# A change to a kernel

A Trainium2 kernel in Tile for eight cores. Each change is traced through the code before it is run; then its result is given, and at the end why.

## The reference

~~~python
import numpy as np
import jax
import jax.numpy as jnp
def _softmax(x, axis=-1):
    return jax.nn.softmax(x, axis=axis)
def _gelu(x):
    return jax.nn.gelu(x, approximate=True)
def _silu(x):
    return jax.nn.silu(x)
def _sigmoid(x):
    return jax.nn.sigmoid(x)
def _layernorm(x, axis=-1, eps=1e-5):
    m = jnp.mean(x, axis=axis, keepdims=True)
    v = jnp.var(x, axis=axis, keepdims=True)
    return (x - m) / jnp.sqrt(v + eps)
def _scatter_add(tgt, idx, src, axis=0):
    return tgt.at[idx].add(src)
def _segment_sum(src, seg, n):
    return jax.ops.segment_sum(src, seg, n)
kernel_name = 'mk_conv_attn_hybrid_d2_conv_nchw128_cc7736'
def setup_float32(seed: int = 0):
    np.random.seed(seed)
    _w = jnp.asarray
    def _rec_inputs():
        import jax
        import jax.numpy as jnp
        _gk = jax.random.key(0)
        x = -0.0002928 + 1 * jax.random.normal(jax.random.fold_in(_gk, 1), (32, 128, 32, 32), jnp.float32)
        return x
    x = _rec_inputs()
    def _L0_conv_setup():
        import jax, jax.numpy as jnp
        import numpy as np
        PAD = 1
        key = jax.random.key(0)
        k1, k2, k3 = jax.random.split(key, 3)
        N, C, F, H, W, HH, WW = (32, 128, 128, 32, 32, 3, 3)
        x = jax.random.normal(k1, (N, C, H, W), dtype=jnp.float32)
        weight = jax.random.normal(k2, (F, C, HH, WW), dtype=jnp.float32) * 0.05
        bias = jax.random.normal(k3, (F,), dtype=jnp.float32) * 0.05
        return {'x': x, 'weight': weight, 'bias': bias}
    _L0_conv_all = _L0_conv_setup()
    _L0_conv_in = {k: v for k, v in _L0_conv_all.items() if k in ('weight', 'bias', )}
    del _L0_conv_all
    def _L1_attn_setup():
        import jax, jax.numpy as jnp
        import numpy as np
        SCALE = 0.1
        TEMP = 0.5
        EPS = 1e-06
        key = jax.random.key(0)
        k1, = jax.random.split(key, 1)
        x = jax.random.normal(k1, (4, 4096, 128), dtype=jnp.float32)
        ln_weight = jnp.ones((128,), dtype=jnp.float32)
        ln_bias = jnp.zeros((128,), dtype=jnp.float32)
        return {'x': x, 'ln_weight': ln_weight, 'ln_bias': ln_bias}
    _L1_attn_all = _L1_attn_setup()
    _L1_attn_in = {k: v for k, v in _L1_attn_all.items() if k in ('ln_weight', 'ln_bias', )}
    del _L1_attn_all
    def _L1_ffn_setup():
        import jax, jax.numpy as jnp
        import numpy as np
        B, N, D, C, E, K = (8, 8192, 128, 128, 8, 2)
        key = jax.random.key(0)
        k0, k1, k2 = jax.random.split(key, 3)
        x = jax.random.normal(k0, (B, N, D), dtype=jnp.float32)
        router_w = jax.random.normal(k1, (D, E), dtype=jnp.float32) * 0.05
        router_b = jnp.zeros((E,), dtype=jnp.float32)
        expert_w = jax.random.normal(k2, (E, D, C), dtype=jnp.float32) * (1.0 / np.sqrt(D))
        expert_b = jnp.zeros((E, C), dtype=jnp.float32)
        return {'x': x, 'router_w': router_w, 'router_b': router_b, 'expert_w': expert_w, 'expert_b': expert_b}
    _L1_ffn_all = _L1_ffn_setup()
    _L1_ffn_in = {k: v for k, v in _L1_ffn_all.items() if k in ('router_w', 'router_b', 'expert_w', 'expert_b', )}
    del _L1_ffn_all
    return {
        "x": x,
        "L0_conv_weight": _L0_conv_in["weight"],
        "L0_conv_bias": _L0_conv_in["bias"],
        "L1_attn_ln_weight": _L1_attn_in["ln_weight"],
        "L1_attn_ln_bias": _L1_attn_in["ln_bias"],
        "L1_ffn_router_w": _L1_ffn_in["router_w"],
        "L1_ffn_router_b": _L1_ffn_in["router_b"],
        "L1_ffn_expert_w": _L1_ffn_in["expert_w"],
        "L1_ffn_expert_b": _L1_ffn_in["expert_b"],
    }
def reference_float32(x, L0_conv_weight, L0_conv_bias, L1_attn_ln_weight, L1_attn_ln_bias, L1_ffn_router_w, L1_ffn_router_b, L1_ffn_expert_w, L1_ffn_expert_b):
    import jax
    import jax.numpy as jnp
    def _L0_conv_ref(x, weight, bias):
        import jax, jax.numpy as jnp
        import numpy as np
        PAD = 1
        N, C, H, W = x.shape
        F, _, HH, WW = weight.shape
        pad = PAD
        out_H = H - HH + 1 + 2 * pad
        out_W = W - WW + 1 + 2 * pad
        HHH = max(out_H, HH)
        WWW = max(out_W, WW)
        init_H = H + 2 * pad + HHH - 1
        init_W = W + 2 * pad + WWW - 1
        xp = jnp.pad(x, ((0, 0), (0, 0), (pad, init_H - pad - H), (pad, init_W - pad - W)))
        wp = jnp.pad(weight, ((0, 0), (0, 0), (0, init_H - HH), (0, init_W - WW)))
        xf = jnp.fft.rfft2(xp)
        wf = jnp.fft.rfft2(wp)
        of = jnp.einsum('nchw,fchw->nfhw', xf, jnp.conj(wf))
        out = jnp.fft.irfft2(of, s=(init_H, init_W))[..., :out_H, :out_W]
        return out + bias[None, :, None, None]
    def _L1_attn_ref(x, ln_weight, ln_bias):
        import jax, jax.numpy as jnp
        import numpy as np
        SCALE = 0.1
        TEMP = 0.5
        EPS = 1e-06
        xn = x / jnp.maximum(jnp.linalg.norm(x, axis=-1, keepdims=True), 1e-12)
        sim = jnp.einsum('bnd,bmd->bnm', xn, xn) / TEMP
        sim = jax.nn.softmax(sim, axis=-1)
        sim = sim + jax.nn.softmax(sim, axis=-2)
        x_neg = jnp.einsum('bnm,bmd->bnd', sim, x)
        y = x - SCALE * x_neg
        mu = jnp.mean(y, axis=-1, keepdims=True)
        var = jnp.mean((y - mu) ** 2, axis=-1, keepdims=True)
        out = (y - mu) / jnp.sqrt(var + EPS) * ln_weight + ln_bias
        return out
    def _L1_ffn_ref(x, router_w, router_b, expert_w, expert_b):
        import jax, jax.numpy as jnp
        import numpy as np
        B, N, D, C, E, K = (8, 8192, 128, 128, 8, 2)
        router_probs = jax.nn.softmax(x @ router_w + router_b, axis=-1)
        top_p, top_i = jax.lax.top_k(router_probs, K)
        top_p = top_p / jnp.sum(top_p, axis=-1, keepdims=True)
        expert_out = jnp.einsum('bnd,edc->bnec', x, expert_w) + expert_b
        gathered = jnp.take_along_axis(expert_out, top_i[..., None], axis=2)
        return jnp.einsum('bnk,bnkc->bnc', top_p, gathered)
    def _gn(v, G=32, eps=1e-5):
        B_, C_, H_, W_ = v.shape
        g = v.reshape(B_, G, C_ // G, H_, W_)
        m = jnp.mean(g, axis=(2, 3, 4), keepdims=True)
        s = jnp.var(g, axis=(2, 3, 4), keepdims=True)
        return ((g - m) / jnp.sqrt(s + eps)).reshape(v.shape)
    def _ln_c(v, eps=1e-6):
        m = jnp.mean(v, axis=1, keepdims=True)
        s = jnp.var(v, axis=1, keepdims=True)
        return (v - m) / jnp.sqrt(s + eps)
    def _ln_t(v, eps=1e-5):
        m = jnp.mean(v, axis=-1, keepdims=True)
        s = jnp.var(v, axis=-1, keepdims=True)
        return (v - m) / jnp.sqrt(s + eps)
    def _to_tokens(v):
        B_, C_, H_, W_ = v.shape
        return v.reshape(B_, C_, H_ * W_).transpose(0, 2, 1)
    def _from_tokens(t, like):
        B_, C_, H_, W_ = like.shape
        return t.transpose(0, 2, 1).reshape(B_, C_, H_, W_)
    x = x + _L0_conv_ref(_gn(x), L0_conv_weight, L0_conv_bias)
    t = _to_tokens(x)
    t = t + _L1_attn_ref(_ln_t(t), L1_attn_ln_weight, L1_attn_ln_bias)
    t = t + _L1_ffn_ref(_ln_t(t), L1_ffn_router_w, L1_ffn_router_b, L1_ffn_expert_w, L1_ffn_expert_b)
    x = _from_tokens(t, x)
    return x
_drawn_inputs = setup_float32
def setup_float32(seed=0):
    import zlib
    import numpy as np
    out = dict(_drawn_inputs(seed))
    spreads = {'L1_attn_ln_weight': (1.0, 0.2),
     'L1_attn_ln_bias': (0.0, 0.1),
     'L1_ffn_router_b': (0.0, 0.1),
     'L1_ffn_expert_b': (0.0, 0.342)}
    factors = {}
    for name, (base, spread) in spreads.items():
        noise = np.random.default_rng([zlib.crc32(name.encode()), seed]).standard_normal(out[name].shape)
        drawn = base * np.exp(spread * noise) if base else spread * noise
        out[name] = jnp.asarray(drawn.astype(out[name].dtype))
    for name, factor in factors.items():
        out[name] = (out[name] * factor).astype(out[name].dtype)
    return out
def setup_inputs():
    return {k: jnp.asarray(v).astype(jnp.bfloat16) for k, v in setup_float32(0).items()}
def reference(**inputs):
    out = reference_float32(**{k: v.astype(jnp.float32) for k, v in inputs.items()})
    return jax.tree.map(lambda v: v.astype(jnp.bfloat16), out)
~~~

## The kernel

This version passes the check below.

~~~python
import math
from contextlib import nullcontext
from concourse import bass, mybir
from concourse.libnrt import CoreAddress, get_dma_mask_from_physical
from concourse.masks import make_identity
from concourse.replica_groups import logical_to_physical_core_id
ACTF = mybir.ActivationFunctionType
ALU = mybir.AluOpType
AX = mybir.AxisListType
F32 = mybir.dt.float32
BF16 = mybir.dt.bfloat16
LN2 = math.log(2.0)
PSB = {"S": 2, "pa": 3, "m": 1}
def input_shard_spec():
    return {"x": (("core_a", "core_b", "hbm"), None, None, None)}
def kernel(tc, ins, outs):
    nc = tc.nc
    PE, ACT, DVE, POOL, SP = nc.tensor, nc.scalar, nc.vector, nc.gpsimd, nc.sync
    NI = 4
    out = outs[0]
    out_v = out[:, :, :, :].rearrange("(r i) c h w -> i c r (h w)", i=NI)
    def bc(ap, shape):
        return ap.broadcast_to(shape)
    with (
        tc.sbuf_pool(name="const", bufs=1) as cp,
        tc.sbuf_pool(name="big", bufs=2) as bp,
        tc.sbuf_pool(name="mid", bufs=2) as mp,
        tc.sbuf_pool(name="small", bufs=3) as sp,
        tc.tile_pool(name="dram", bufs=4, space=bass.MemoryType.DRAM) as dp,
        tc.psum_pool(name="ps", bufs=1) as pp,
    ):
        ACT.preload_act_table_set("natural_log_exp_and_others")
        xr = cp.tile([128, NI, 1024], BF16, name="xr")
        def load_x(i):
            SP.dma_start(out=xr[:, i, :], in_=ins["x"][i].rearrange("c h w -> c (h w)"))
        load_x(0)
        wf = cp.tile([128, 128, 9], BF16, name="wf")
        ACT.dma_start(out=wf[:], in_=ins["L0_conv_weight"][:, :, :, :].rearrange("f c i j -> f c (i j)"))
        ident = cp.tile([128, 128], BF16, name="ident")
        make_identity(nc, ident[:])
        grp = cp.tile([128, 128], F32, name="grp")
        POOL.memset(grp[:], 0.25)
        g3 = grp[:].rearrange("p (a b) -> p a b", b=4)
        POOL.affine_select(out=g3, in_=g3, compare_op=ALU.is_ge, fill=0.0, base=0, pattern=[[-4, 32], [0, 4]], channel_multiplier=1)
        POOL.affine_select(out=g3, in_=g3, compare_op=ALU.is_ge, fill=0.0, base=3, pattern=[[4, 32], [0, 4]], channel_multiplier=-1)
        cbias = {}
        for v in (1e-5, 18 * LN2, 1e-6):
            t = cp.tile([128, 1], F32, name="c%d" % len(cbias))
            POOL.memset(t[:], float(v))
            cbias[v] = t
        xps = []
        for k in range(2):
            t = cp.tile([128, 3, 34, 32], BF16, name="xp%d" % k)
            DVE.memset(t[:, :, 0, :], 0.0)
            DVE.memset(t[:, :, 33, :], 0.0)
            DVE.memset(t[:, 0, :, 0:1], 0.0)
            DVE.memset(t[:, 2, :, 31:32], 0.0)
            xps.append(t)
        rows = {}
        for nm, key, n in (("cb", "L0_conv_bias", 128), ("lw", "L1_attn_ln_weight", 128), ("lb", "L1_attn_ln_bias", 128), ("rb", "L1_ffn_router_b", 8)):
            t = cp.tile([128, n], BF16, name=nm)
            ACT.dma_start(out=t[:], in_=ins[key][:].unsqueeze(0).broadcast_to([128, n]))
            rows[nm] = t
        for i in range(1, NI):
            load_x(i)
        we = cp.tile([128, 8, 128], BF16, name="we")
        ACT.dma_start(out=we[:], in_=ins["L1_ffn_expert_w"][:, :, :].rearrange("e d c -> d e c"))
        rw = cp.tile([128, 8], BF16, name="rw")
        ACT.dma_start(out=rw[:], in_=ins["L1_ffn_router_w"][:, :])
        evs = [cp.tile([128, 7, 512], BF16, name="ev%d" % k) for k in range(4)]
        gcount = [0]
        st = [dict(parts=[]) for _ in range(NI)]
        def group_norm(imgs, on_act):
            n, nm = len(imgs), imgs[0]
            mv = sp.tile([128, n, 2], F32, name="mv%d" % nm, bufs=1)
            for k, i in enumerate(imgs):
                if on_act:
                    junk = mp.tile([128, 1024], BF16, name="junk", tag="xn", bufs=1)
                    ACT.activation(junk[:], xr[:, i, :], ACTF.Identity, scale=1.0 / 1024, accum_out=mv[:, k, 0:1])
                    ACT.activation(junk[:], xr[:, i, :], ACTF.Square, scale=1.0 / 32, accum_out=mv[:, k, 1:2])
                else:
                    gs = sp.tile([128, 2, 6], F32, name="gs%d" % nm, bufs=1)
                    for h in range(2):
                        DVE.bn_stats(out=gs[:, h, :], in_=xr[:, i, 512 * h : 512 * h + 512])
                    DVE.bn_aggr(out=mv[:, k, :], in_=gs[:].rearrange("p a b -> p (a b)"))
                    DVE.scalar_tensor_tensor(out=mv[:, k, 1:2], in0=mv[:, k, 0:1], scalar=mv[:, k, 0:1], in1=mv[:, k, 1:2], op0=ALU.mult, op1=ALU.add)
            yield
            pg = pp.tile([128, n, 2], F32, name="pg", tag="m", bufs=1)
            PE.matmul(pg[:].rearrange("p a b -> p (a b)"), grp[:], mv[:].rearrange("p a b -> p (a b)"))
            gm = sp.tile([128, n, 2], F32, name="gm%d" % nm, bufs=1)
            DVE.tensor_copy(out=gm[:], in_=pg[:])
            gv = sp.tile([128, n], F32, name="gv%d" % nm, bufs=1)
            DVE.tensor_tensor(out=gv[:], in0=gm[:, :, 0], in1=gm[:, :, 0], op=ALU.mult)
            DVE.tensor_tensor(out=gv[:], in0=gm[:, :, 1], in1=gv[:], op=ALU.subtract)
            gl = sp.tile([128, n], F32, name="gl%d" % nm, bufs=1)
            ACT.activation(gl[:], gv[:], ACTF.Ln, bias=cbias[1e-5][:])
            gr = sp.tile([128, n], F32, name="gr%d" % nm, bufs=1)
            ACT.activation(gr[:], gl[:], ACTF.Exp, scale=-0.5)
            gb = sp.tile([128, n], F32, name="gb%d" % nm, bufs=1)
            DVE.scalar_tensor_tensor(out=gb[:], in0=gm[:, :, 0], scalar=-1.0, in1=gr[:], op0=ALU.mult, op1=ALU.mult)
            for k, i in enumerate(imgs):
                st[i].update(gsc=gr[:, k : k + 1], gbi=gb[:, k : k + 1])
        def ln_stats(src, n, pre):
            bs = sp.tile([128, n, 6], F32, name=pre + "bs")
            mv = sp.tile([128, n, 2], F32, name=pre + "mv")
            for b in range(n):
                DVE.bn_stats(out=bs[:, b, :], in_=src[:, b, :])
                DVE.bn_aggr(out=mv[:, b, :], in_=bs[:, b, :])
            return mv
        def rstd_of(mv, n, eps, pre):
            lv = sp.tile([128, n], F32, name=pre + "lv")
            ACT.activation(lv[:], mv[:, :, 1], ACTF.Ln, bias=cbias[eps][:])
            r = sp.tile([128, n], F32, name=pre + "r")
            ACT.activation(r[:], lv[:], ACTF.Exp, scale=-0.5)
            return r
        def a_conv(i):
            d = st[i]
            xp = xps[i % 2]
            x3 = xr[:, i, :].rearrange("p (h w) -> p h w", w=32)
            for eng, j, o0, i0, n in ((DVE, 1, 0, 0, 32), (POOL, 0, 1, 0, 31), (DVE, 2, 0, 1, 31)):
                d["xl" + eng.engine.name] = eng.tensor_scalar(out=xp[:, j, 1:33, o0 : o0 + n], in0=x3[:, :, i0 : i0 + n], scalar1=d["gsc"], scalar2=d["gbi"], op0=ALU.mult, op1=ALU.add)
            t = mp.tile([128, 8, 128], F32, name="t", bufs=3)
            bs = sp.tile([128, 8, 6], F32, name="abs")
            mv = sp.tile([128, 8, 2], F32, name="amv")
            d.update(t=t, mv=mv)
            for h in range(0, 8, 2):
                pc = pp.tile([128, 2, 128], F32, name="pc", tag="pa", bufs=3)
                for k in range(2):
                    b = h + k
                    PE.matmul(pc[:, k, :], xr[:, i, 128 * b : 128 * b + 128], ident[:], start=True, stop=False)
                    for tap in (1, 4, 7, 2, 5, 8, 0, 3, 6):
                        ti, tj = divmod(tap, 3)
                        PE.matmul(pc[:, k, :], xp[:, tj, 4 * b + ti : 4 * b + ti + 4, :].rearrange("p a b -> p (a b)"), w["wt"][:, tap, :], start=False, stop=(tap == 6))
                    if k == 0:
                        yield
                DVE.tensor_tensor(out=t[:, h : h + 2, :], in0=pc[:], in1=bc(rows["cb"][:].unsqueeze(1), [128, 2, 128]), op=ALU.add)
                for b in range(h, h + 2):
                    DVE.bn_stats(out=bs[:, b, :], in_=t[:, b, :])
                    DVE.bn_aggr(out=mv[:, b, :], in_=bs[:, b, :])
                yield
        def a_chain(i):
            d = st[i]
            t, mv = d["t"], d["mv"]
            lv = sp.tile([128, 2, 8], F32, name="alv")
            DVE.tensor_scalar(out=lv[:, 0, :], in0=mv[:, :, 1], scalar1=1e-5, scalar2=None, op0=ALU.add)
            DVE.scalar_tensor_tensor(out=lv[:, 1, :], in0=lv[:, 0, :], scalar=1e-24 / 128, in1=mv[:, :, 1], op0=ALU.mult, op1=ALU.max)
            lq = sp.tile([128, 2, 8], F32, name="alq")
            ACT.activation(lq[:], lv[:], ACTF.Ln, scale=2.0**36)
            rs = sp.tile([128, 2, 8], F32, name="ars")
            ACT.activation(rs[:], lq[:], ACTF.Exp, scale=-0.5, bias=cbias[18 * LN2][:])
            rstd, xs = rs[:, 0, :], rs[:, 1, :]
            nmu = sp.tile([128, 8], F32, name="nmu")
            DVE.tensor_scalar(out=nmu[:], in0=mv[:, :, 0], scalar1=-1.0, scalar2=None, op0=ALU.mult)
            xb = sp.tile([128, 8], F32, name="xb")
            DVE.tensor_tensor(out=xb[:], in0=nmu[:], in1=xs, op=ALU.mult)
            xn = mp.tile([128, 8, 128], BF16, name="xn", bufs=1)
            z = mp.tile([128, 8, 128], BF16, name="z")
            zab = mp.tile([128, 8, 2, 128], BF16, name="zab")
            for b in range(5, 8):
                ACT.activation(xn[:, b, :], t[:, b, :], ACTF.Identity, scale=xs[:, b : b + 1], bias=xb[:, b : b + 1])
            for b in range(5):
                DVE.tensor_scalar(out=xn[:, b, :], in0=t[:, b, :], scalar1=mv[:, b, 0:1], scalar2=xs[:, b : b + 1], op0=ALU.subtract, op1=ALU.mult)
            nM = sp.tile([128, 8], F32, name="nM")
            DVE.tensor_tensor(out=nM[:], in0=xs, in1=xs, op=ALU.mult)
            DVE.scalar_tensor_tensor(out=nM[:], in0=nM[:], scalar=-2.0, in1=mv[:, :, 1], op0=ALU.mult, op1=ALU.mult)
            eM = sp.tile([128, 2, 8], F32, name="eM")
            ACT.activation(eM[:, 0, :], nM[:], ACTF.Exp, scale=-1.0)
            ACT.activation(eM[:, 1, :], nM[:], ACTF.Exp, scale=1.0)
            rA = sp.tile([128, 8], F32, name="rA")
            DVE.tensor_tensor(out=rA[:], in0=rstd, in1=eM[:, 0, :], op=ALU.mult)
            for b in range(8):
                POOL.tensor_scalar(out=z[:, b, :], in0=t[:, b, :], scalar1=nmu[:, b : b + 1], scalar2=rstd[:, b : b + 1], op0=ALU.add, op1=ALU.mult)
            for b in range(8):
                if i == 0:
                    DVE.tensor_scalar(out=zab[:, b, 0, :], in0=z[:, b, :], scalar1=eM[:, 0, b : b + 1], scalar2=None, op0=ALU.mult)
                    continue
                POOL.tensor_scalar(out=zab[:, b, 0, :], in0=t[:, b, :], scalar1=nmu[:, b : b + 1], scalar2=rA[:, b : b + 1], op0=ALU.add, op1=ALU.mult)
            POOL.tensor_tensor(out=t[:], in0=t[:], in1=bc(rows["lb"][:].unsqueeze(1), [128, 8, 128]), op=ALU.add)
            yield
            pt = pp.tile([128, 8, 128], BF16, name="pt", tag="S", bufs=2)
            for b in range(8):
                PE.transpose(pt[:, b, :], xn[:, b, :], ident[:])
            xnT = mp.tile([128, 1024], BF16, name="xnT")
            ACT.copy(xnT[:], pt[:].rearrange("p a b -> p (a b)"))
            d.update(xnT=xnT, nM=nM, eM=eM, z=z, zab=zab, tb=t)
        def stage_b(i):
            d = st[i]
            E = bp.tile([128, 8, 1024], BF16, name="E")
            rsum = sp.tile([128, 8], F32, name="rsum")
            ri = sp.tile([128, 8], F32, name="ri")
            xnT = d["xnT"]
            for m in range(8):
                ps = pp.tile([128, 1024], F32, name="ps", tag="S", bufs=2)
                for h in range(2):
                    PE.matmul(ps[:, 512 * h : 512 * h + 512], xnT[:, 128 * m : 128 * m + 128], xnT[:, 512 * h : 512 * h + 512])
                ACT.activation(E[:, m, :], ps[:], ACTF.Exp, scale=2.0 / 128, bias=d["nM"][:, m : m + 1], accum_out=rsum[:, m : m + 1])
                if m % 2 == 1:
                    DVE.reciprocal(out=ri[:, m - 1 : m + 1], in_=rsum[:, m - 1 : m + 1])
                    for b in (m - 1, m):
                        DVE.tensor_scalar(out=d["zab"][:, b, 1, :], in0=d["z"][:, b, :], scalar1=ri[:, b : b + 1], scalar2=-0.1, op0=ALU.mult, op1=ALU.mult)
                if m < 7:
                    yield
            sA = sp.tile([128, 8], F32, name="sA")
            DVE.scalar_tensor_tensor(out=sA[:], in0=ri[:], scalar=-0.1, in1=d["eM"][:, 1, :], op0=ALU.mult, op1=ALU.mult)
            d.update(E=E, sA=sA)
        def c_av(i, b0, n):
            d = st[i]
            E, z, zab, sA = d["E"], d["z"], d["zab"], d["sA"]
            u = mp.tile([128, n, 128], F32, name="u%d" % n, tag="u", bufs=2)
            y = mp.tile([128, n, 128], F32, name="y%d" % n, tag="y", bufs=3)
            bs = sp.tile([128, n, 6], F32, name="cbs%d" % n)
            mv = sp.tile([128, n, 2], F32, name="cmv%d" % n)
            for p in range(n // 2):
                pa = pp.tile([128, 2, 2, 128], F32, name="pa", tag="pa", bufs=3)
                for k in range(2):
                    q = 2 * p + k
                    nb = b0 + q
                    for m in range(8):
                        PE.matmul(pa[:, k].rearrange("p a b -> p (a b)"), E[:, m, 128 * nb : 128 * nb + 128], zab[:, m].rearrange("p a b -> p (a b)"), start=(m == 0), stop=False)
                    PE.matmul(pa[:, k, 1, :], ident[:], z[:, nb, :], start=False, stop=True)
                    if k == 0:
                        yield
                for k in range(2):
                    q = 2 * p + k
                    ACT.activation(u[:, q, :], pa[:, k, 0, :], ACTF.Copy, scale=sA[:, b0 + q : b0 + q + 1])
                yl = DVE.tensor_tensor(out=y[:, 2 * p : 2 * p + 2, :], in0=pa[:, :, 1, :], in1=u[:, 2 * p : 2 * p + 2, :], op=ALU.add)
                for q in (2 * p, 2 * p + 1):
                    DVE.bn_stats(out=bs[:, q, :], in_=y[:, q, :])
                    DVE.bn_aggr(out=mv[:, q, :], in_=bs[:, q, :])
                if p < n // 2 - 1:
                    yield
            d["parts"].append(dict(b0=b0, n=n, y=y, mv=mv))
            d["yl"] = yl
        def c_chain(i, part, dma=True):
            d = st[i]
            pd = d["parts"][part]
            b0, n, y, mv = pd["b0"], pd["n"], pd["y"], pd["mv"]
            r2 = rstd_of(mv, n, 1e-6, "c%d" % n)
            nb2 = sp.tile([128, n], F32, name="nb2%d" % n)
            DVE.scalar_tensor_tensor(out=nb2[:], in0=mv[:, :, 0], scalar=-1.0, in1=r2[:], op0=ALU.mult, op1=ALU.mult)
            o = mp.tile([128, n, 128], BF16, name="o%d" % n, tag="o", bufs=2)
            t2b = mp.tile([128, n, 128], BF16, name="t2b%d" % n, tag="t2b", bufs=2)
            bs = sp.tile([128, n, 6], F32, name="ebs%d" % n)
            mv3 = sp.tile([128, n, 2], F32, name="emv%d" % n)
            nw = min(n, 4)
            for h in range(n // nw):
                sl = slice(nw * h, nw * h + nw)
                for b in range(nw * h, nw * h + nw):
                    if b % 2:
                        POOL.tensor_scalar(out=o[:, b, :], in0=y[:, b, :], scalar1=r2[:, b : b + 1], scalar2=nb2[:, b : b + 1], op0=ALU.mult, op1=ALU.add)
                    else:
                        ACT.activation(o[:, b, :], y[:, b, :], ACTF.Identity, scale=r2[:, b : b + 1], bias=nb2[:, b : b + 1])
                DVE.tensor_tensor(out=o[:, sl, :], in0=o[:, sl, :], in1=bc(rows["lw"][:].unsqueeze(1), [128, nw, 128]), op=ALU.mult)
                DVE.tensor_tensor(out=t2b[:, sl, :], in0=o[:, sl, :], in1=d["tb"][:, b0 + nw * h : b0 + nw * h + nw, :], op=ALU.add)
                for b in range(nw * h, nw * h + nw):
                    DVE.bn_stats(out=bs[:, b, :], in_=t2b[:, b, :])
                    pd["cl"] = DVE.bn_aggr(out=mv3[:, b, :], in_=bs[:, b, :])
            r3 = rstd_of(mv3, n, 1e-5, "e%d" % n)
            yield
            pt = pp.tile([128, n, 128], BF16, name="pt2", tag="m", bufs=1)
            for b in range(n):
                PE.transpose(pt[:, b, :], t2b[:, b, :], ident[:])
            t2T = mp.tile([128, n, 128], BF16, name="t2T%d" % n, tag="t2T", bufs=4)
            ACT.copy(t2T[:], pt[:])
            yield
            pl = pp.tile([128, n, 8], F32, name="pl", tag="m", bufs=1)
            for b in range(n):
                PE.matmul(pl[:, b, :], t2T[:, b, :], w["rwh"][:], start=True, stop=False)
                PE.matmul(pl[:, b, :], t2T[:, b, :], w["rwl"][:], start=False, stop=True)
            S8 = [128, n, 8]
            r3b = bc(r3[:].unsqueeze(2), S8)
            l = sp.tile(S8, F32, name="l%d" % n)
            for b in range(n):
                DVE.scalar_tensor_tensor(out=l[:, b, :], in0=pl[:, b, :], scalar=r3[:, b : b + 1], in1=w["rbt"][:], op0=ALU.mult, op1=ALU.add)
            mx = sp.tile(S8, F32, name="mx%d" % n)
            for b in range(n):
                DVE.max(out=mx[:, b, :], in_=l[:, b, :])
            dl = sp.tile([128, n, 9], F32, name="dl%d" % n)
            DVE.tensor_tensor(out=dl[:, :, 0:8], in0=l[:], in1=bc(mx[:, :, 0:1], S8), op=ALU.subtract)
            DVE.tensor_tensor(out=dl[:, :, 8:9], in0=mx[:, :, 1:2], in1=mx[:, :, 0:1], op=ALU.subtract)
            el = sp.tile([128, n, 9], F32, name="el%d" % n)
            ACT.activation(el[:], dl[:], ACTF.Exp)
            k1 = sp.tile(S8, F32, name="k1%d" % n)
            DVE.tensor_tensor(out=k1[:], in0=l[:], in1=bc(mx[:, :, 1:2], S8), op=ALU.is_ge)
            den = sp.tile([128, n, 1], F32, name="den%d" % n)
            DVE.tensor_scalar(out=den[:], in0=el[:, :, 8:9], scalar1=1.0, scalar2=None, op0=ALU.add)
            DVE.reciprocal(out=den[:], in_=den[:])
            DVE.tensor_tensor(out=k1[:], in0=k1[:], in1=el[:, :, 0:8], op=ALU.mult)
            g = sp.tile([128, 2, 8, 8], BF16, name="g%d" % n, bufs=2)
            if n < 8:
                POOL.memset(g[:], 0.0)
            DVE.tensor_tensor(out=k1[:], in0=k1[:], in1=bc(den[:], S8), op=ALU.mult)
            DVE.tensor_tensor(out=g[:, 0, :n, :], in0=k1[:], in1=r3b, op=ALU.mult)
            DVE.tensor_copy(out=g[:, 1, :n, :], in_=k1[:])
            pd.update(g=g, t2T=t2T, dma=dma)
            yield
            pgt = pp.tile([128, 128], BF16, name="pgt", tag="m", bufs=1)
            PE.transpose(pgt[:], g[:].rearrange("p a b e -> p (a b e)"), ident[:])
            gT = sp.tile([128, 128], BF16, name="gT")
            gl = DVE.tensor_copy(out=gT[:], in_=pgt[:])
            gbc = None
            if dma:
                gbc = bp.tile([128, 8, n, 128], BF16, name="gbc%d" % n, tag="gbc", bufs=4)
                gd = dp.tile([8, n, 128], BF16, name="gd%d" % n)
                SP.dma_start(out=gd[:, :, :].rearrange("e b t -> b e t"), in_=gT[0 : 8 * n, :])
                for h in range(2):
                    gl = SP.dma_start(out=gbc[:, 4 * h : 4 * h + 4].rearrange("p a b t -> p (a b t)"), in_=gd[4 * h : 4 * h + 4, :, :].rearrange("e b t -> (e b t)").unsqueeze(0).broadcast_to([128, 4 * n * 128]))
            pd.update(gT=gT, gbc=gbc, gl=gl)
        def gather(ev, ob, N):
            with tc.collective(replica_groups=[list(range(8))], shared_outs=[ev[:]], sems=1, alternate_barrier_sems=True) as cc:
                for arm in tc.SwitchCoreId([mybir.EngineType.Pool], n=256):
                    r = arm.logical % 8
                    base = arm.logical - r
                    phys = [logical_to_physical_core_id(base + k, arm.node_id_4) for k in range(8)]
                    masks = [get_dma_mask_from_physical(phys[k], phys[0]) for k in range(8)]
                    if r == 0:
                        cc.wait_entry_barrier(synchronizes=[ev[:]])
                        cc.wait_inc(cc.sems[0], sum(bin(m).count("1") for m in masks[1:]), acquire=[ev[:]], expected_ns=4000)
                    else:
                        dst = CoreAddress.from_physical(phys[0])
                        cc.remote_dma(ev[:, r - 1, :N], ob[:], remote_sem=cc.sems[0], pid=dst.pnc, routing_id=dst.rid, dma_engine_mask=masks[r])
        def experts(pf, t2T, gT, zs, nb, b0, es):
            if 0 in es:
                PE.matmul(pf[:], ident[:], t2T, start=True, stop=False, skip_group_check=True)
                for k in range(nb):
                    PE.matmul(pf[:, 128 * k : 128 * k + 128], w["bsel"][:, b0 + k, :], gT[:], start=False, stop=False, skip_group_check=True)
            for e in es:
                PE.matmul(pf[:], w["wec"][:, e, :], zs[:, e, :], start=False, stop=(e == 7), skip_group_check=True)
        def send(ob, N):
            ev = evs[gcount[0] % len(evs)]
            gcount[0] += 1
            gather(ev, ob, N)
            return ev
        def put(i, c0, N, ob, ev):
            SP.dma_start(out=out_v[i][:, 0, c0 : c0 + N], in_=ob[:])
            SP.dma_start(out=out_v[i][:, 1:8, c0 : c0 + N], in_=ev[:, :, :N])
        def stage_d(i, part, after, npool):
            pd = st[i]["parts"][part]
            gb = pd["gbc"][:].rearrange("p e b t -> p e (b t)")
            t2T = pd["t2T"][:].rearrange("p a b -> p (a b)")
            N = 512
            with tc.issue_after(after().ins):
                for e in range(0, 8 - npool, 2):
                    k = min(2, 8 - npool - e)
                    DVE.tensor_tensor(out=gb[:, e : e + k, :], in0=bc(t2T.unsqueeze(1), [128, k, N]), in1=gb[:, e : e + k, :], op=ALU.mult)
            for e in range(8 - npool, 8):
                POOL.tensor_tensor(out=gb[:, e, :], in0=t2T, in1=gb[:, e, :], op=ALU.mult)
            yield
            pf = pp.tile([128, N], F32, name="pf", tag="pa", bufs=3)
            experts(pf, t2T, pd["gT"], gb, 4, 0, range(8))
            ob = mp.tile([128, N], BF16, name="ob", tag="ob", bufs=4)
            ACT.copy(ob[:], pf[:])
            ev = send(ob, N)
            yield
            put(i, 128 * pd["b0"], N, ob, ev)
        def stage_e(i, part, b0, nb):
            pd = st[i]["parts"][part]
            N = 128 * nb
            g = pd["g"]
            t2T = pd["t2T"][:, b0 : b0 + nb, :].rearrange("p a b -> p (a b)")
            zs = bp.tile([128, 8, N], BF16, name="zs%d" % N, tag="gbc", bufs=4)
            q = 512 // N
            t2q = bc(t2T.unsqueeze(1), [128, q, N])
            def gates(e):
                pb = pp.tile([128, 2, q, N], F32, name="pb%d" % N, tag="S", bufs=2)
                for k in range(2 * q):
                    for b in range(nb):
                        PE.matmul(pb[:, k // q, k % q, 128 * b : 128 * b + 128], bc(g[:, 0, b0 + b, e + k : e + k + 1], [128, 128]), ident[:])
                DVE.tensor_tensor(out=zs[:, e : e + q, :], in0=pb[:, 0], in1=t2q, op=ALU.mult)
                z1 = zs[:, e + q : e + 2 * q, :]
                ACT.copy(z1, pb[:, 1])
                DVE.tensor_tensor(out=z1, in0=t2q, in1=z1, op=ALU.mult)
            gates(0)
            gates(2 * q)
            yield
            pf = pp.tile([128, N], F32, name="pf%d" % N, tag="pa", bufs=3)
            experts(pf, t2T, pd["gT"], zs, nb, b0, range(2 * q))
            if q == 1:
                gates(4)
                experts(pf, t2T, pd["gT"], zs, nb, b0, (2, 3))
                gates(6)
                experts(pf, t2T, pd["gT"], zs, nb, b0, (4, 5))
                experts(pf, t2T, pd["gT"], zs, nb, b0, (6, 7))
            else:
                experts(pf, t2T, pd["gT"], zs, nb, b0, (4, 5, 6, 7))
            ob = mp.tile([128, N], BF16, name="ob%d" % N, tag="ob", bufs=4)
            ACT.copy(ob[:], pf[:])
            ev = send(ob, N)
            yield
            put(i, 128 * (pd["b0"] + b0), N, ob, ev)
        def conv_weights():
            wt = cp.tile([128, 9, 128], BF16, name="wt")
            for t0 in range(0, 9, 8):
                n = min(8, 9 - t0)
                pw = pp.tile([128, 8, 128], BF16, name="pw", tag="S", bufs=2)
                for k in range(n):
                    PE.transpose(pw[:, k, :], wf[:, :, t0 + k], ident[:])
                ACT.copy(wt[:, t0 : t0 + n, :], pw[:, :n, :])
            w["wt"] = wt
        def other_weights():
            o128 = cp.tile([128, 128], BF16, name="o128")
            POOL.memset(o128[:], 1.0 / 128)
            wec = cp.tile([128, 8, 128], BF16, name="wec")
            for h in range(2):
                pm = pp.tile([128, 4, 128], F32, name="pm", tag="m", bufs=1)
                PE.matmul(pm[:].rearrange("p a b -> p (a b)"), o128[:], we[:, 4 * h : 4 * h + 4, :].rearrange("p a b -> p (a b)"))
                DVE.tensor_tensor(out=wec[:, 4 * h : 4 * h + 4, :], in0=we[:, 4 * h : 4 * h + 4, :], in1=pm[:], op=ALU.subtract)
                yield
            pm = pp.tile([128, 8], F32, name="pm", tag="m", bufs=1)
            PE.matmul(pm[:], o128[:], rw[:])
            rwc = cp.tile([128, 8], F32, name="rwc")
            rwh = cp.tile([128, 8], BF16, name="rwh")
            rwl = cp.tile([128, 8], BF16, name="rwl")
            DVE.tensor_tensor(out=rwc[:], in0=rw[:], in1=pm[:], op=ALU.subtract)
            DVE.tensor_copy(out=rwh[:], in_=rwc[:])
            DVE.tensor_tensor(out=rwl[:], in0=rwc[:], in1=rwh[:], op=ALU.subtract)
            tie = cp.tile([128, 8], F32, name="tie")
            POOL.iota(tie[:], [[1, 8]], base=0, channel_multiplier=0, allow_small_or_imprecise_dtypes=True)
            rbt = cp.tile([128, 8], F32, name="rbt")
            with tc.issue_after(st[1]["xlDVE"].ins):
                DVE.scalar_tensor_tensor(out=rbt[:], in0=tie[:], scalar=-1e-7, in1=rows["rb"][:], op0=ALU.mult, op1=ALU.add)
            bsel = cp.tile([128, 8, 128], BF16, name="bsel")
            POOL.memset(bsel[:], 0.0)
            for b in range(8):
                SP.dma_start(out=bsel[64 + 8 * b : 72 + 8 * b, b, :], in_=ins["L1_ffn_expert_b"][:, :])
            w.update(rwh=rwh, rwl=rwl, rbt=rbt, wec=wec, bsel=bsel)
        def steps(gen, n=100):
            for _ in range(n):
                try:
                    next(gen)
                except StopIteration:
                    return
        def mix(*gens):
            gens = list(gens)
            while gens:
                for g in list(gens):
                    try:
                        next(g)
                    except StopIteration:
                        gens.remove(g)
        w = {}
        G = dict(gn0=group_norm([0], False), gn1=group_norm([1], True), gn2=group_norm([2, 3], False), ow=other_weights())
        for i in range(NI):
            G["cv%d" % i], G["ac%d" % i], G["sb%d" % i] = a_conv(i), a_chain(i), stage_b(i)
            for k, c in enumerate("ab"):
                G["av%d%s" % (i, c)] = c_av(i, 4 * k, 4)
                G["cc%d%s" % (i, c)] = c_chain(i, k, dma=(i < 3))
        for i in range(2):
            for k, c in enumerate("ab"):
                G["d%d%s" % (i, c)] = stage_d(i, k, lambda i=i: st[i + 1]["yl"], 3)
        for k, c in enumerate("ab"):
            G["d2" + c] = stage_d(2, k, lambda k=k: st[3]["parts"][k]["cl"], 4)
        G["d3a"], G["d3b"], G["d3c"] = stage_e(3, 0, 0, 4), stage_e(3, 1, 0, 2), stage_e(3, 1, 2, 2)
        def go(plan):
            for tok in plan.split():
                name, _, n = tok.partition("*")
                for _ in range(int(n or 1)):
                    next(G[name], None)
        with tc.manual_schedule(engines={mybir.EngineType.PE}):
            go("gn0*2")
            conv_weights()
            go("gn1 cv0*4 gn1 cv0*5 ac0")
            with tc.issue_after(st[0]["xlDVE"].ins):
                go("gn2")
            go("cv1*3 ac0*2 sb0 gn2*2 sb0*2 cv1 sb0 cv1 cv1 sb0 cv1 cv1 ac1 sb0 cv1 cv2 sb0 cv2 cv2 ow sb0 cv2 cv2 ow ac1 cv2 cv2 ow*2 cv2 sb1 cv2 ac2")
            go("av0a sb1 av0a*2 sb1 av0a*2 cc0a sb1 av0b sb1 av0b ac2 sb1 av0b sb1 cc0a av0b*2 cc0b sb1")
            go("av1a cc0a sb2 av1a sb2 av1a cc0b sb2 av1a sb2 cc0a av1a cc1a cc0b sb2 av1b sb2 av1b sb2 av1b cc1a cc0b sb2 av1b cc1a av1b cc1b sb2*2")
            with tc.issue_after(st[1]["xlPool"].ins):
                for ev in evs:
                    for k in range(7):
                        POOL.memset(ev[:, k, :], 0.0)
            go("cv3*4 cc1b cv3*2 cc1a cv3*4 ac3 cc1b d0a*2 d0b av2a*2 cc1b ac3 d0b sb3")
            go("av2a sb3 av2a*2 d0a d0b cc2a sb3 av2b sb3 cc2a av2b sb3 av2b sb3 cc2a av2b*2 cc2b sb3*2 d1a*2 cc2a cc2b d1b")
            go("av3a cc2b av3a d1a d1b av3a*3 cc3a cc2b d1b av3b*2 cc3a av3b*3 cc3b cc3a d2a*2 cc3b cc3a cc3b d2b d3a d2b cc3b d2a d3a d2b d3b d3a d3b d3c d3b d3c d3c")
~~~

## The check

Each version is built for the chip and then run in the instruction-level simulator with its race detector on. The run must end, and the outputs must be finite and agree with the reference within bounds. A version can fail by a data race, a semaphore race, a deadlock, NaN or inf, wrong values, a read of memory that it has not written, or a refusal by the build. The simulator fills memory that was never written with NaN and refuses most reads of bytes that still belong to an earlier tile. Tile gives a tile its slot at its first write; tiles of one tag take their slots in the order in which the code first writes them, while other ready work may be reordered; a deadlock over slots is found when the kernel is built.

## Change 1, to the kernel above

~~~diff
--- before.py
+++ after.py
@@ -246,10 +246,7 @@
             for h in range(n // nw):
                 sl = slice(nw * h, nw * h + nw)
                 for b in range(nw * h, nw * h + nw):
-                    if b % 2:
-                        POOL.tensor_scalar(out=o[:, b, :], in0=y[:, b, :], scalar1=r2[:, b : b + 1], scalar2=nb2[:, b : b + 1], op0=ALU.mult, op1=ALU.add)
-                    else:
-                        ACT.activation(o[:, b, :], y[:, b, :], ACTF.Identity, scale=r2[:, b : b + 1], bias=nb2[:, b : b + 1])
+                    ACT.activation(o[:, b, :], y[:, b, :], ACTF.Identity, scale=r2[:, b : b + 1], bias=nb2[:, b : b + 1])
                 DVE.tensor_tensor(out=o[:, sl, :], in0=o[:, sl, :], in1=bc(rows["lw"][:].unsqueeze(1), [128, nw, 128]), op=ALU.mult)
                 DVE.tensor_tensor(out=t2b[:, sl, :], in0=o[:, sl, :], in1=d["tb"][:, b0 + nw * h : b0 + nw * h + nw, :], op=ALU.add)
                 for b in range(nw * h, nw * h + nw):
@@ -456,19 +453,20 @@
                 name, _, n = tok.partition("*")
                 for _ in range(int(n or 1)):
                     next(G[name], None)
-        with tc.manual_schedule(engines={mybir.EngineType.PE}):
-            go("gn0*2")
-            conv_weights()
-            go("gn1 cv0*4 gn1 cv0*5 ac0")
-            with tc.issue_after(st[0]["xlDVE"].ins):
-                go("gn2")
-            go("cv1*3 ac0*2 sb0 gn2*2 sb0*2 cv1 sb0 cv1 cv1 sb0 cv1 cv1 ac1 sb0 cv1 cv2 sb0 cv2 cv2 ow sb0 cv2 cv2 ow ac1 cv2 cv2 ow*2 cv2 sb1 cv2 ac2")
-            go("av0a sb1 av0a*2 sb1 av0a*2 cc0a sb1 av0b sb1 av0b ac2 sb1 av0b sb1 cc0a av0b*2 cc0b sb1")
-            go("av1a cc0a sb2 av1a sb2 av1a cc0b sb2 av1a sb2 cc0a av1a cc1a cc0b sb2 av1b sb2 av1b sb2 av1b cc1a cc0b sb2 av1b cc1a av1b cc1b sb2*2")
-            with tc.issue_after(st[1]["xlPool"].ins):
-                for ev in evs:
-                    for k in range(7):
-                        POOL.memset(ev[:, k, :], 0.0)
-            go("cv3*4 cc1b cv3*2 cc1a cv3*4 ac3 cc1b d0a*2 d0b av2a*2 cc1b ac3 d0b sb3")
-            go("av2a sb3 av2a*2 d0a d0b cc2a sb3 av2b sb3 cc2a av2b sb3 av2b sb3 cc2a av2b*2 cc2b sb3*2 d1a*2 cc2a cc2b d1b")
-            go("av3a cc2b av3a d1a d1b av3a*3 cc3a cc2b d1b av3b*2 cc3a av3b*3 cc3b cc3a d2a*2 cc3b cc3a cc3b d2b d3a d2b cc3b d2a d3a d2b d3b d3a d3b d3c d3b d3c d3c")
+        go("gn0*2")
+        conv_weights()
+        go("gn1 cv0*4 gn1 cv0*5 ac0")
+        go("cv1*3 ac0*2")
+        with tc.issue_after(st[0]["xlDVE"].ins):
+            go("gn2")
+        go("sb0*2 cv1 sb0 cv1 sb0 cv1 sb0 cv1 gn2*2 sb0 cv1 ac1 ow sb0 ow cv1 sb0 ow cv1 sb0 ow*2")
+        go("av0a*2 ac1 av0a sb1*2 av0a*2 sb1 cc0a av0b sb1 av0b sb1 av0b sb1 av0b*2 sb1 cc0b cv2 sb1")
+        go("cv2*2 cc0a cv2*3 cc0a cv2*3 ac2 av1a cc0b av1a cc0a*2 av1a cc0b av1a*2 ac2*2 cc1a")
+        with tc.issue_after(st[2]["xlPool"].ins):
+            for ev in evs:
+                for k in range(7):
+                    POOL.memset(ev[:, k, :], 0.0)
+        go("av1b sb2 av1b sb2 av1b sb2 cc0b*2 av1b*2 cc1b sb2 cv3*2 d0a sb2 cv3*2 cc1a sb2 cv3*2 sb2 cc1a cv3*3 sb2*2 ac3 d0b cc1b")
+        go("d0a cc1a*2 d0b cc1b av2a*2 ac3*2 sb3 av2a sb3 cc1b*2 d0a*2 d0b*2 av2a*2 cc2a sb3 av2b sb3 av2b sb3 av2b sb3 av2b*2 cc2b sb3*3")
+        go("d1a cc2a d1a d1b cc2a d1b av3a cc2b av3a cc2a*2 cc2b av3a*3 cc3a av3b*2 cc2b*2 d1a*2 d1b*2 av3b*3 cc3b")
+        go("cc3a cc3a cc3b cc3b cc3a cc3b d2a*2 d3a*2 d2a d2b*2 d3a d3b*2 d2b d3c*2 d3b d3c")
~~~

### Trace

1. The diff, hunk by hunk.
 - `c_chain`: odd blocks of `o` move from `POOL.tensor_scalar` to `ACT.activation(... ACTF.Identity ...)`; touched are `o`, `y`, `r2`, `nb2`.
 - `tc.manual_schedule(engines={PE})` goes, so PE order is left to the scheduler.
 - The `go` plans are rewritten: `gn2` comes after `cv1*3 ac0*2`, the `ev` memsets hang on `st[2]["xlPool"]`, and the tail runs both `cc3` chains before `d2a`. Tags concerned: `pa` (3), `S` (2), `m` (1), `gT` (3), `t2T` (4), `gbc` (4), `g` (2), `ob` (4), `evs` (4).

2. Is the ACT form equal? The POOL line gave `y*r2 + nb2`; Identity gives `scale*in + bias` with the same [128,1] F32 pointers, as the even blocks did. `y` and `o` are in SBUF. The Trainium skill's ScalarE page states exactly that affine. The later DVE multiply by `lw` reads `o` after all four writes through tile tracking. Same values, legal operands.

3. Does every generator finish, and is every name set before it is read? Calls with work: `gn` 2, `cv` 8 (the ninth only ends), `ac` 2, `sb` 8, `av` 4, `cc` 4, `d` 3, `ow` 3.
 - First trips: `cv1` reaches 3, then four more, then the eighth just before `ac1`, so `amv` is complete there. `sb0` takes 2+3, then its sixth, seventh and eighth before `av0a`, so `E` and `sA` exist. `ow` has three calls before `cc0a`, and `rbt` needs `st[1]["xlDVE"]`, set by the first `cv1`.
 - Middle: `cv2` goes 1, 3, 6, 9, then `ac2`. `gn2*2` precedes `cv2`. The memset hook `st[2]["xlPool"]` is set by `cv2`. `d0a` needs `st[1]["yl"]`, set by `av1a` and again by `av1b`, and `gbc`, set by `cc0a` call 4. `cc0b*2` supplies call 4 before `d0b`.
 - Last: `cc3a` calls 2,3,4 and `cc3b` calls 2,3,4 precede `d2a`. `d2a`, `d3a`, `d2b`, `d3b`, `d3c` each get three calls, so all puts are emitted. No missing key or unfinished stage.

4. SBUF slots: does a first write demand a slot whose old tile is still used later in code?
 - `t` (3): t3 in `cv3` takes t0, last read in `cc0b` call 1, earlier.
 - `z`, `zab`, `E`, `xnT` (2): image 2 follows `av0b` or `sb0`; `ac3` and `sb3` follow `av1b`.
 - `y` (3): `av1b` takes the slot of `av0a`, read in `cc0a` call 1, earlier. `t2b` (2): `cc1a` call 1 follows `cc0a` call 2, and the later pairs hold likewise.
 - `t2T` (4): `cc2a` call 2 takes 0a after `d0a` call 2; `cc3b` call 2 takes 1b after `d1b` call 2.
 - `g` (2): `cc3b` call 3 takes 2b's after `cc2b` call 4.
 - `gbc` (4): order 0a 0b 1a 1b 2a 2b zs3a zs3b zs3c; zs3c takes 2a after `d2a` call 2.
 - `gT` (3): order 0a 0b 1a 1b 2a 2b 3a 3b. `cc1b` call 4 follows `d0a` call 2; 2a, 2b and 3a find `d0b`, `d1a`, `d1b` already emitted. But 3b takes 2a's slot, and 2a is read by `experts` in `d2a` call 2, which is coded after `cc3b` call 4. This one stands open.

5. Is the `gT` inversion a cycle? `DVE.tensor_copy(out=gT[:], in_=pgt[:])` for 3b must wait until the `bsel` matmuls of `d2a` have read gT 2a. Those need `pf` (tag `pa`), `gb`, `t2T` and `bsel`. The `pa` tiles before that `pf` are those of `av3b`, evacuated without gT 3b. The DVE products of `d2a` are ordered after `cl` of `cc3a` call 1, not after the copy; its POOL products read only `t2T` and `gbc`. gT 3b is read first in `d3b`, and the `pgt` it leaves waiting holds `m`, which no later tile wants. So nothing `d2a` needs waits on gT 3b. PE order is no longer pinned and DVE work was never pinned, so `d2a` is ready work that can overtake the blocked copy. An inversion in code order, but not a dependency cycle.

6. PSUM slots. `m` tiles (`pg`, `pm`, `pt2`, `pl`, `pgt`) and `S` tiles (`pw`, `pt`, `ps`, `pb`) are filled and evacuated inside one step. A `pa` tile spans at most two steps of one generator; while `cv1` call 3 leaves a half-filled `pc` open, only `sb0` on `S` and `gn2` intervene. Three slots suffice everywhere, and total banks are unchanged: 4+3+1 = 8.

7. Can free PE order break accumulation? In `pc`, both halves share one bank, and the k=1 start matmul reads only `xr` and `ident`. If it slipped between the start of k=0 and its taps, the bits of the whole bank would clear and the residual would be overwritten; the Trainium skill's PSUM page states that effect. Is the order held? Both halves belong to one tile and one bank; bank-level dependencies give two TensorE instructions queue order, so the pair keeps code order without a semaphore. Matmuls here use all 128 rows, so the row-tile exception does not apply. The same covers `pa[:, k]`, `pl[:, b]` and the blocks of `pf`. PE completes matmuls in program order.

8. `evs` reuse. Sends: d0a 0, d0b 1, d1a 2, d1b 3, d2a 0, d3a 1, d2b 2, d3b 3, d3c 0. Put of d0a precedes send d2a; d0b precedes d3a; d1a precedes d2b; d1b precedes d3b; put of d2a precedes send d3c. Each gather keeps `shared_outs=[ev[:]]`, so a remote write waits for the receiver's buffer. Two sends ahead of a put occurred in the old plan too (`d0a`, `d0b`). `ob` (4) follows the same pattern and closes with it.

9. Are the `ev` memsets before any use? They are coded before `d0a` call 2 and write all seven slices, with the gather declaring `ev[:]` shared. The hook only delays POOL work after `cv2`'s pool op, which depends on no `ev`. `xp` reuse by `cv2` and `cv3` follows the finished `cv0` and `cv1` reads, with WAR edges.

10. Weighing. No certain fault emerges. The riskiest new access is gT of `cc3b`, whose slot awaits a reader coded later; it closes because `experts(pf, t2T, pd["gT"], gb, 4, 0, range(8))` of `d2a` depends on nothing downstream of that copy. A slot deadlock is the remaining possibility, then lost accumulation from PE reordering. The forecast is a pass.

Verdict before the run: it passes the check (chance of passing: 79 in 100).

### Result

The version passed the check.

## Why change 1 passed

A near version gave wrong values:

~~~text
AssertionError: relative error 3.278915e-01 > 2e-2
assert 0.32789152547338235 < 0.02
~~~

From that version to this one:

~~~diff
--- before.py
+++ after.py
@@ -470,3 +470,3 @@
         go("d0a cc1a*2 d0b cc1b av2a*2 ac3*2 sb3 av2a sb3 cc1b*2 d0a*2 d0b*2 av2a*2 cc2a sb3 av2b sb3 av2b sb3 av2b sb3 av2b*2 cc2b sb3*3")
         go("d1a cc2a d1a d1b cc2a d1b av3a cc2b av3a cc2a*2 cc2b av3a*3 cc3a av3b*2 cc2b*2 d1a*2 d1b*2 av3b*3 cc3b")
-        go("cc3a cc3a cc3b cc3b cc3a cc3b d2a*2 d3a*2 d2b*2 d3b*2 d3c*2 d2a d2b d3a d3b d3c")
+        go("cc3a cc3a cc3b cc3b cc3a cc3b d2a*2 d3a*2 d2a d2b*2 d3a d3b*2 d2b d3c*2 d3b d3c")
~~~

The easiest break is reuse of the four `evs` buffers. They are `cp` tiles chosen by `evs[gcount[0] % len(evs)]`, so no tag rotation protects them, and tracking follows only the order of the code. Nine sends take indices 0 to 8: `d0a` 0, `d0b` 1, `d1a` 2, `d1b` 3, then `d2a` 0, `d3a` 1, `d2b` 2, `d3b` 3, `d3c` 0. So `put` of `d2a` must be coded before the send of `d3c`. The passing tail `d2a*2 d3a*2 d2a d2b*2 d3a d3b*2 d2b d3c*2 d3b d3c` does this.

The near version's tail runs `d3c*2` and only then the third `d2a`. On core 0 `cc.wait_inc` with `acquire=[ev[:]]` makes every later read of the buffer wait for the announced count, so that put reads `ev[:, :, :N]` of buffer 0 after `d3c` gathered into it: 256 of its 512 columns then hold image 3's tokens. Everything is ordered, so no race is reported; the values are finite and wrong.

The message fits: 256 of 4096 columns times 7 of 8 cores is 0.0547 of the output, and unrelated values there give about sqrt(2 × 0.0547) = 0.33 against the reported 0.3279. The rule comes from the code; the message does not name the pair.

On a chip. No chip run of this version is shown, and a pass in the simulator leaves that open.

The trace in hindsight. The forecast was right. Step 8 decided it: it listed the nine sends and named "put of d2a precedes send d3c", exactly the order that the near version breaks. Step 10 ranked the `gT` slot as riskiest instead; the pass settles that doubt, since no cycle was found at build.

Step 6 is false in "only `sb0` on `S` and `gn2` intervene": `ac0*2` also stands between `cv1*3` and the next `cv1`, and its `pt` takes tag `S`. Its conclusion for `pa` stands.

Step 5 is also loose in listing `gb` among the needs of the `bsel` matmuls: in `experts` they read only `bsel` and `gT`, and `gb` enters with the later `wec` matmuls. Its conclusion stands.

To carry over. When a plan reorders sends and puts over a hand-rotated set of buffers, number the sends modulo the buffer count and check that each put is coded before the next send to the same buffer; a tool that tracks code order will faithfully order a wrong sequence.
